# A change to a kernel

A Trainium2 kernel in raw Bass. Each change is traced through the code before it is run; then its result is given, and at the end why.

## The inputs

The reference program's inputs, by name, type and shape:

~~~text
x: float32 [16, 256, 256]
cond_256: float32 [16, 64]
cond_64: float32 [16, 64]
mask_SxS_bk1: bool [256, 256]
L0_cond_input_basis: float32 [64, 256]
L0_cond_mode_to_rank: float32 [64, 64]
L0_cond_output_basis: float32 [64, 256]
L1_cond_Wq: float32 [256, 256]
L1_cond_Wk: float32 [256, 256]
L1_cond_Wv: float32 [256, 256]
L1_cond_Wo: float32 [256, 256]
L1_cond_g1w: float32 [256, 64]
L1_cond_g1b: float32 [256]
L1_cond_b1w: float32 [256, 64]
L1_cond_b1b: float32 [256]
L1_cond_g2w: float32 [256, 64]
L1_cond_g2b: float32 [256]
L1_cond_b2w: float32 [256, 64]
L1_cond_b2b: float32 [256]
L1_cond_gate_w: float32 [1024, 256]
L1_cond_hid_w: float32 [1024, 256]
L1_cond_out_w: float32 [256, 1024]
L2_cond_Wqkv: float32 [768, 256]
L2_cond_bqkv: float32 [768]
L2_cond_Wout: float32 [256, 256]
L2_cond_bout: float32 [256]
L2_cond_Wc1: float32 [256, 320]
L2_cond_bc1: float32 [256]
L2_cond_Wc2: float32 [16, 256]
L2_cond_bc2: float32 [16]
L2_cond_We1: float32 [256, 64]
L2_cond_be1: float32 [256]
L2_cond_We2: float32 [256, 256]
L2_cond_be2: float32 [256]
L2_cond_ln_g: float32 [256]
L2_cond_ln_b: float32 [256]
L3_cond_Wq: float32 [256, 256]
L3_cond_Wk: float32 [256, 256]
L3_cond_Wv: float32 [256, 256]
L3_cond_Wo: float32 [256, 256]
L3_cond_rms_scale: float32 [256]
L3_cond_Wc: float32 [512, 64]
L3_cond_bc: float32 [512]
~~~

## The kernel

This version passes the check below. Parts that the changes do not touch are left out, as marked.

~~~python
from contextlib import ExitStack
import numpy as np
import concourse.bass as bass
from concourse import mybir
F32 = mybir.dt.float32
F32R = mybir.dt.float32r
BF16 = mybir.dt.bfloat16
ALU = mybir.AluOpType
ACT = mybir.ActivationFunctionType
AX = mybir.AxisListType.X
P = 128
NBATCH, S, D = 16, 256, 256
H, HD = 16, 16
TC, DC = S // P, D // P
C = 64
HC = C // 2
CA = C + 1
FF = 1024
FC = FF // P
HG = 4
NG = H // HG
HW = 32
PBUF = 8
LAYERS = (1, 2, 3)
FI = 0.3 * 0.7
BIG = -1e30
SHIFT = 96
SCORE_ROWS, SHIFTED_ROWS = SHIFT, SHIFT + 2
G1, B1, G2, B2, C1, SPEC, RANK, FIELD, SILU = 0, 2, 4, 6, 8, 10, 11, 12, 14
NV = 15
class Event:
    def __init__(self, sem, per):
        self.sem, self.per = sem, per
    def at(self, b, k):
        return b * self.per + k
class Ring:
    def __init__(self, sem, banks, readers):
        self.banks, self.readers, self.uses = banks, readers, list(readers)
        self.full = Event(sem, len(readers))
    def bank(self, use):
        return self.banks[self.uses.index(use) % len(self.banks)]
    def wait_filled(self, eng, b, use):
        eng.wait_ge(self.full.sem, self.full.at(b, self.uses.index(use) + 1))
        return self.bank(use)
    def wait_free(self, pe, b, use):
        u, n = self.uses.index(use), len(self.banks)
        if u >= n:
            event, k = self.readers[self.uses[u - n]]
            pe.wait_ge(event.sem, event.at(b, k))
        else:
            event, _ = self.readers[self.uses[u::n][-1]]
            pe.wait_ge(event.sem, event.at(b, 0))
        return self.bank(use)
def order_of(layer):
    out = []
    def add(side, what, first=0, end=None):
        out.extend((side, what, n) for n in range(first, first + 1 if end is None else end))
    maxima_here = 11 if layer == 1 else H
    maxima_after = {h: 1 for h in range(H - maxima_here, H)} if layer == 1 else {h: 1 + (h == 9) for h in range(1, H)}
    head = lambda *steps: [("head", *step) for step in steps]
    between = {1: {1: head(["cond"]), 4: head(["squares"]), 7: head(["xn"]), 9: head(["xT"]), 11: [("next", "load")]},
               2: {0: head(["stage"]), 3: [("middle", "coh2")], 6: head(["xT"]), 10: head(["q"]), 12: head(["split", 0])},
               3: {0: [("tail", "resid")] + head(["stage"]), 5: [("back", "mod")], 6: head(["xT"]), 10: head(["q"]),
                   12: head(["split", 0])}}[layer]
    add("back", "vectors")
    maxima = 0
    for h in range(H):
        add("back", "probs", h)
        for step in between.get(h, ()):
            add(*step)
        if h % HG == 1 and h > HG:
            add("back", "pv", h // HG - 1)
        add("middle", "smax", maxima, maxima + maxima_after.get(h, 0))
        maxima += maxima_after.get(h, 0)
    assert maxima == maxima_here
    add("back", "pv", NG - 1)
    if layer == 1:
        add("head", "q")
        add("head", "split", 0)
        add("back", "tok")
        add("head", "k")
        add("head", "split", 1)
        add("back", "oT")
        add("head", "v")
        add("back", "wo")
    else:
        add("middle", "max")
        add("head", "k")
        add("head", "split", 1)
        add("back", "tok")
        if layer == 2:
            add("back", "sumv")
        add("head", "v")
        add("back", "oT")
        if layer == 2:
            add("head", "coh1")
        add("back", "wo")
    if layer == 1:
        add("middle", "smax", maxima_here, H - 3)
        add("next", "spec")
        add("middle", "smax", H - 3)
        add("back", "yn")
        add("middle", "smax", H - 2)
        add("next", "rank")
        add("middle", "smax", H - 1)
        add("back", "yT")
        add("middle", "max")
        add("back", "ffn", 0, FC)
        add("back", "down")
    else:
        add("next", "load")
    return out
def cond_resid_kernel(nc, ins, out):
    with ExitStack() as ctx:
        def sb(name, shape, dt=F32):
            return ctx.enter_context(nc.sbuf_tensor(name, shape, dt))
        def sem(name):
            return ctx.enter_context(nc.semaphore(name))
        banks = [ctx.enter_context(nc.psum_tensor(f"bank{i}", [P, 512], F32)) for i in range(8)]
        o_bank = banks[6:8]
        probs = sb("probs", [P, PBUF, TC, S])
        probs_flat = probs[:, :, :, :].rearrange("p h t s -> p (h t s)")
        class Carver:
            def __init__(self, flat):
                self.flat, self.at = flat, 0
            def __call__(self, shape):
                size = int(np.prod(shape[1:]))
                piece = self.flat[0:shape[0], self.at:self.at + size]
                self.at += size
                if len(shape) == 2:
                    return piece
                names = [f"d{i}" for i in range(len(shape) - 1)]
                return piece.rearrange(f"p ({' '.join(names)}) -> p {' '.join(names)}", **dict(zip(names, shape[1:])))
# ... lines 134 to 148 left out
        w_basis = sb("w_basis", [P, DC, C])
        w_outb = sb("w_outb", [C, D])
        w_gate, w_hid = sb("w_gate", [P, DC, FF]), sb("w_hid", [P, DC, FF])
        wqkvo = {1: sb("wqkvo1", [P, 4, DC, D])}
        for n, over in ((2, w_gate), (3, w_hid)):
            wqkvo[n] = over[:, :, :].rearrange("p a (b d) -> p (a b) d", d=D).rearrange("p (m c) d -> p m c d", c=DC)
        w_down = sb("w_down", [P, FC, D])
        w_c1 = sb("w_c1", [P, DC, D])
        w_c2 = sb("w_c2", [P, DC, H])
        bqk = sb("bqk", [P, 4])
        bv_rows, bout_rows = sb("bv_rows", [P, D]), sb("bout_rows", [P, D])
        bc2_rows = sb("bc2_rows", [P, H])
        w_mod = sb("w_mod", [CA, 2 * D])
        rms_rows = sb("rms_rows", [P, D])
# ... lines 163 to 171 left out
        vp = [sb(f"vp{i}", [P, TC, H, HW]) for i in range(2)]
        coh = [sb(f"coh{i}", [P, TC, H]) for i in range(2)]
        cur_f, cur_b = sb("cur_f", [P, NV]), sb("cur_b", [P, NV])
# ... lines 175 to 177 left out
        xt = sb("xt", [P, DC, S])
        qk = sb("qk", [P, 4, S])
        qk_hi, qk_lo = sb("qk_hi", [P, 4, S], F32R), sb("qk_lo", [P, 4, S], F32R)
        rowmax = sb("rowmax", [P, TC, H])
        nm_hi, nm_lo = sb("nm_hi", [H, S], F32R), sb("nm_lo", [H, S], F32R)
        rz = sb("rz", [P, TC, H])
        on = sb("on", [P, TC, D])
        ot = sb("ot", [P, DC, S])
# ... lines 186 to 209 left out
        s_ld0, s_ld = sem("s_ld0"), {n: sem(f"s_ld{n}") for n in LAYERS}
        s_memset = sem("s_memset")
        s_vch, s_pe0, s_act0, s_pool0 = sem("s_vch"), sem("s_pe0"), sem("s_act0"), sem("s_pool0")
        s_setup = sem("s_setup")
        def ev(name, per):
            return Event(sem(name), per)
# ... lines 216 to 219 left out
        th_ok, act1_ok, hm_ok = ev("th_ok", FC), ev("act1_ok", FC), ev("hm_ok", FC)
        c1_ok, zz_ok, ez_ok, coh_ok = ev("c1_ok", DC), ev("zz_ok", 1), ev("ez_ok", 1), ev("coh_ok", 3)
        sumv_ok = ev("sumv_ok", 1)
        rz_coh, on_field, attn2_ok = ev("rz_coh", 1), ev("on_field", TC), ev("attn2_ok", 1)
        rz_some, attn3_ok, sq3, ms3, inv3 = ev("rz_some", 1), ev("attn3_ok", 1), ev("sq3", TC), ev("ms3", 1), ev("inv3", 1)
        mod_full = ev("mod_full", 1)
        mod_l_ok, mod_ok, mod_sum, stored = ev("mod_l_ok", 1), ev("mod_ok", 2), ev("mod_sum", 3), ev("stored", 16)
        class Layer:
            def __init__(self, n):
                self.n = n
                self.cur_f, self.cur_b = ev(f"cur_f{n}", 1), ev(f"cur_b{n}", 1)
                self.staged, self.xt = ev(f"staged{n}", 1), ev(f"xt{n}", DC)
                self.q, self.k, self.vp = ev(f"q{n}", 1), ev(f"k{n}", 1), ev(f"vp{n}", 1)
                self.qk_hi, self.qk_lo, self.stacked = ev(f"qk_hi{n}", 2), ev(f"qk_lo{n}", 2), ev(f"stacked{n}", 16 * 6)
                self.rowmax, self.nm, self.shifted = ev(f"rowmax{n}", H), ev(f"nm{n}", 2), ev(f"shifted{n}", 32)
                self.probs, self.pv, self.o_raw = ev(f"probs{n}", H), ev(f"pv{n}", NG), ev(f"o_raw{n}", 2)
                self.rz, self.on, self.ot, self.x_new = ev(f"rz{n}", TC), ev(f"on{n}", TC), ev(f"ot{n}", 1), ev(f"x_new{n}", 1)
                head = {"spec": (h_spec_ok, 1), "rank": (h_rank_ok, 1), "cond": (x1_ok, 1)} if n == 1 else {}
                head |= {"xT": (self.xt, DC), "q": (self.q, 1), "k": (self.k, 1), "v": (self.vp, 1)}
                if n == 2:
                    head |= {"coh1": (c1_ok, DC), "coh2": (zz_ok, 1)}
                self.head = Ring(sem(f"head_full{n}"), banks[0:2], head)
                middle = {f"s{h}": (self.rowmax, h + 1) for h in range(H)} | {"max": (self.nm, 2)}
                self.middle = Ring(sem(f"middle_full{n}"), banks[2:4], middle)
                back = {f"p{h}": (self.probs, h + 1) for h in range(H)}
                back |= {"tok0": (self.on, 1), "tok1": (self.on, 2), "oT": (self.ot, 1)}
                back |= {"wo": ((y_ok, attn2_ok, attn3_ok)[n - 1], 1)}
                if n == 1:
                    back |= {"yT": (yt_ok, DC)} | {f"ffn{f}": (hm_ok, f + 1) for f in range(FC)} | {"down": (self.x_new, 1)}
                self.back = Ring(sem(f"back_full{n}"), banks[4:6], back)
        lay = {n: Layer(n) for n in LAYERS}
        L3 = lay[3]
        def run_layer(eng, L, step):
            order = order_of(L.n)
            def phase(b, par, *sides):
                for side, what, n in order:
                    if side in sides:
                        ahead = ("tail", "back", "middle", "head", "next").index(side) - 1
                        step(what, n, b + ahead, (par + ahead) % 2)
            phase(-3, 1, "next")
            phase(-2, 0, "head", "next")
            phase(-1, 1, "middle", "head", "next")
            phase(0, 0, "back", "middle", "head", "next")
            phase(1, 1, "tail", "back", "middle", "head", "next")
            with eng.Fori(1, NBATCH // 2 - 2) as j:
                phase(2 * j, 0, "tail", "back", "middle", "head", "next")
                phase(2 * j + 1, 1, "tail", "back", "middle", "head", "next")
            phase(NBATCH - 4, 0, "tail", "back", "middle", "head", "next")
            phase(NBATCH - 3, 1, "tail", "back", "middle", "head")
            phase(NBATCH - 2, 0, "tail", "back", "middle")
            phase(NBATCH - 1, 1, "tail", "back")
            phase(NBATCH, 0, "tail")
        def layer_gate(eng, n):
            if n == 1:
                eng.wait_ge(s_setup, 1)
            else:
                eng.wait_ge(lay[n - 1].x_new.sem, NBATCH)
            eng.wait_ge(s_ld[n], 16 * len(loads[n]))
        def rows(name, n):
            return ins[name].rearrange("(a d) -> a d", a=1).to_broadcast([n, ins[name].shape[0]])
        loads0 = [(ident, "ident"), (raw, "raw"), (raw_t, "raw_t"), (raw_t2, "raw_t2"), (below, "below"), (cond_a, "cond_a"),
                  (cond_w, "cond_w"), (we1, "we1"), (we2, "we2"), (be2, "be2"), (ln_gb, "ln_gb"), (pe_t, "pe_t"),
                  (w_basis, "w_basis"), (w_outb, "w_outb"), (mask_q, "mask_q"), (mask_k, "mask_k"),
                  (bqk, "bqk")]
        loads = {
            1: [(wqkvo[1], "wqkvo1"), (w_gate, "w_gate"), (w_hid, "w_hid"), (w_down, "w_down")],
            2: [(wqkvo[2], "wqkvo2"), (w_c1, "w_c1"), (w_c2, "w_c2"), (bv_rows, "bv"), (bout_rows, "bout"), (bc2_rows, "bc2")],
            3: [(wqkvo[3], "wqkvo3"), (w_mod, "w_mod"), (rms_rows, "rms")],
        }
        mark = {}
        block = ctx.enter_context(nc.Block())
        @block.vector
        def _(dve):
            count = [0]
            def link(a):
                count[0] += 1
                a.then_inc(s_vch, 1)
                dve.wait_ge(s_vch, count[0])
# ... lines 298 to 322 left out
            def eliminate(name):
                link(dve.tensor_copy(gj[:, HC:C], ident[0:HC, 0:HC]))
                for j in range(HC - 1):
                    link(dve.stream_shuffle(gj_row[:], gj[:], mask=[j] * 32))
                    link(dve.reciprocal(gj_c[:, 0:1], gj_row[:, j:j + 1]))
                    link(dve.scalar_tensor_tensor(gj_c[:, 1:2], gj[:, j:j + 1], gj_c[:, 0:1], below[:, j:j + 1], ALU.mult, ALU.mult))
                    link(dve.scalar_tensor_tensor(gj[:], gj_row[:], gj_c[:, 1:2], gj[:], ALU.mult, ALU.add))
                link(dve.tensor_tensor(gj_row[:, 0:HC], gj[:, 0:HC], ident[0:HC, 0:HC], ALU.mult))
                link(dve.tensor_reduce(gj_c[:, 2:3], gj_row[:, 0:HC], AX, ALU.add))
                mark[name] = count[0]
# ... lines 333 to 380 left out
            link(dve.tensor_copy(cvec[:, FIELD:FIELD + TC, :], banks[7][:, 0:TC * NBATCH].rearrange("p (t b) -> p t b", t=TC)))
            dve.wait_ge(s_memset, 19)
            dve.tensor_copy(fs[:, 0:1], fs[:, 1:2]).then_inc(s_setup, 1)
            for n in LAYERS:
                L = lay[n]
                hd, md, bk = L.head, L.middle, L.back
                def step(what, k, b, par):
                    if what == "load":
                        dve.wait_ge(L.xt.sem, L.xt.at(b, 0))
                        if n == 2:
                            dve.wait_ge(c1_ok.sem, c1_ok.at(b, 0))
                        dve.tensor_scalar(cur_f[:], cvec[:, :, b], 1.0, None, ALU.mult).then_inc(L.cur_f.sem, 1)
                    if what == "vectors":
                        if n == 1:
# ... lines 395 to 401 left out
                    if what == "xn":
                        dve.wait_ge(inv1.sem, inv1.at(b, 1))
                        for t in range(TC):
                            dve.tensor_scalar(xn[:, t, :], xres[:, b, t, :], stat[:, 2, t:t + 1], None, ALU.mult).then_inc(xn_ok.sem, 1)
                    if what == "stage":
                        dve.wait_ge(L.xt.sem, L.xt.at(b, 0))
                        dve.tensor_scalar(xn[:], xres[:, b, :, :], 1.0, None, ALU.mult).then_inc(L.staged.sem, 1)
                    if what == "k":
                        dve.wait_ge(L.qk_lo.sem, L.qk_lo.at(b, 0))
                        bank = hd.wait_filled(dve, b, "k")
                        if n == 2:
# ... lines 413 to 417 left out
                    if what == "split":
                        part = slice(DC * k, DC * (k + 1))
                        stands = (L.q, L.k)[k]
                        dve.wait_ge(stands.sem, stands.at(b, 1))
                        if k == 0:
                            dve.wait_ge(L.stacked.sem, L.stacked.at(b, 0))
                        elif not (isinstance(b, int) and b < 2):
                            dve.wait_ge(L.pv.sem, L.pv.at(b - 1, 0))
                        dve.tensor_copy(qk_hi[:, part, :], qk[:, part, :]).then_inc(L.qk_hi.sem, 1)
                    if what == "v" and n == 2:
                        if not (isinstance(b, int) and b < 2):
                            dve.wait_ge(L.pv.sem, L.pv.at(b - 1, 0))
                        bank = hd.wait_filled(dve, b, "v")
                        for t in range(TC):
                            a = dve.tensor_tensor(vp[par][:, t, :, 0:HD], bank[:, t * D:(t + 1) * D].rearrange("p (h d) -> p h d", h=H),
                                                  bv_rows[:, :].rearrange("p (h d) -> p h d", h=H), ALU.add)
                        a.then_inc(L.vp.sem, 1)
                    if what == "coh2":
                        bank = hd.wait_filled(dve, b, "coh2")
# ... lines 437 to 522 left out
                        dve.wait_ge(inv3.sem, inv3.at(b, 1))
                        for t in range(TC):
                            dve.scalar_tensor_tensor(y[:, t, :], y[:, t, :], statb[:, 2, t:t + 1], mod_a[:], ALU.mult, ALU.mult).then_inc(mod_sum.sem, 1)
                layer_gate(dve, n)
                run_layer(dve, L, step)
        @block.sync
        def _(sp):
            for tile, name in loads0:
                sp.dma_start(tile[:], ins[name]).then_inc(s_ld0, 16)
            sp.wait_ge(s_memset, 5)
            sp.dma_start(cvec[0:C, SPEC, :], ins["cond_a"][0:C, :]).then_inc(s_ld0, 16)
            sp.dma_start(cvec[0:C, RANK, :], ins["cond_64t"]).then_inc(s_ld0, 16)
            def load_layer(n):
                for tile, name in loads[n]:
                    src = ins[name]
                    if len(src.shape) == 1:
                        src = rows(name, P)
                    sp.dma_start(tile[:], src).then_inc(s_ld[n], 16)
            load_layer(1)
            for n in LAYERS:
                L = lay[n]
                if n == 2:
                    sp.wait_ge(lay[1].x_new.sem, NBATCH)
                    load_layer(2)
                    load_layer(3)
                def step(what, k, b, par):
                    if what == "load" and n == 1:
                        sp.wait_ge(x1_ok.sem, x1_ok.at(b, 0))
                        sp.wait_ge(s_memset, 1)
                        sp.dma_start(x_in[:], ins["x"][b].rearrange("(t p) d -> p t d", p=P)).then_inc(x_loaded.sem, 16)
                        sp.dma_start(xt_in[:], ins["x_t"][b]).then_inc(x_loaded.sem, 16)
                    if what == "split" and k == 1:
                        def stack(dst, part, first, row):
                            sp.dma_start(dst[HD * row:HD * (row + 1), :, :].bitcast(F32),
                                         part[:, first:first + DC, :].bitcast(F32)).then_inc(L.stacked.sem, 16)
                        sp.wait_ge(L.qk_hi.sem, L.qk_hi.at(b, 2))
                        stack(qs[par], qk_hi, 0, 0)
                        stack(qs[par], qk_hi, 0, 2)
                        stack(ks[par], qk_hi, DC, 0)
                        stack(ks[par], qk_hi, DC, 1)
                        sp.wait_ge(L.qk_lo.sem, L.qk_lo.at(b, 2))
                        stack(qs[par], qk_lo, 0, 1)
                        stack(ks[par], qk_lo, DC, 2)
                    if what == "max":
                        sp.wait_ge(L.nm.sem, L.nm.at(b, 2))
                        for r, part in enumerate((nm_hi, nm_lo)):
                            sp.dma_start(qs[par][SHIFT + r:SHIFT + r + 1, :, :].bitcast(F32),
                                         part[:, :].bitcast(F32)).then_inc(L.shifted.sem, 16)
                    if what == "resid":
                        sp.wait_ge(L3.x_new.sem, L3.x_new.at(b, 1))
                        sp.wait_ge(s_setup, 1)
                        sp.dma_start(out[b].rearrange("(t p) d -> p t d", p=P), xres[:, b, :, :]).then_inc(stored.sem, 16)
                run_layer(sp, L, step)
            sp.wait_ge(stored.sem, 16 * NBATCH)
        @block.gpsimd
        def _(pool):
            clears = [(ones[:], 1.0), (half[:], -0.5), (guard[:], 1e-6), (cvec[:], 0.0), (cvec[C:CA, SILU, :], 1.0)]
            for i in range(2):
                clears += [(qs[i][32:64, :, :].bitcast(F32), 0.0), (qs[i][64:96, :, :].bitcast(F32), 0.0),
                           (ks[i][32:64, :, :].bitcast(F32), 0.0), (ks[i][64:96, :, :].bitcast(F32), 0.0),
                           (ks[i][96:98, :, :].bitcast(F32), 1.0), (vp[i][:, :, :, HD:HW], 0.0), (vp[i][:, :, :, HD:HD + 1], 1.0)]
            assert len(clears) == 19
            for k, (tile, value) in enumerate(clears):
                if k:
                    pool.wait_ge(s_memset, k)
                pool.memset(tile, value).then_inc(s_memset, 1)
            pool.wait_ge(s_memset, len(clears))
            pool.wait_ge(s_vch, mark["var"])
            pool.tensor_tensor(fs[:, 3:4], fs[:, 2:3], half[0:NBATCH, 0:1], ALU.pow).then_inc(s_pool0, 1)
            for name in ("A", "C"):
                pool.wait_ge(s_vch, mark[name])
                pool.tensor_tensor(gj_c[:, 3:4], gj_c[:, 2:3], half[0:HC, 0:1], ALU.pow).then_inc(s_pool0, 1)
            for n in LAYERS:
                L = lay[n]
                def step(what, k, b, par):
                    if what == "squares":
                        rsqrt(b, stat, sq1, ms1, inv1)
                    if what == "split":
                        part = slice(DC * k, DC * (k + 1))
                        pool.wait_ge(L.qk_hi.sem, L.qk_hi.at(b, k + 1))
                        if k == 0:
                            pool.wait_ge(L.stacked.sem, L.stacked.at(b, 0))
                        pool.tensor_tensor(qk_lo[:, part, :], qk[:, part, :], qk_hi[:, part, :], ALU.subtract).then_inc(L.qk_lo.sem, 1)
                    if what == "yn":
                        rsqrt(b, statb, sq2, ms2, inv2)
                        pool.tensor_tensor(xres[:, b, :, :], xres[:, b, :, :], y[:], ALU.add).then_inc(xy_ok.sem, 1)
                    if what == "wo" and n == 2:
                        pool.wait_ge(attn2_ok.sem, attn2_ok.at(b, 1))
                        pool.tensor_tensor(xres[:, b, :, :], xres[:, b, :, :], y[:], ALU.add).then_inc(L.x_new.sem, 1)
                    if what == "resid":
                        pool.wait_ge(mod_sum.sem, mod_sum.at(b, 2))
                        pool.tensor_tensor(y[:], y[:], mod_s[:, :].rearrange("p (a d) -> p a d", a=1).to_broadcast([P, TC, D]), ALU.add)\
                            .then_inc(mod_sum.sem, 1)
                        pool.wait_ge(mod_sum.sem, mod_sum.at(b, 3))
                        pool.tensor_tensor(xres[:, b, :, :], xres[:, b, :, :], y[:], ALU.add).then_inc(L.x_new.sem, 1)
                    if what == "wo" and n == 3:
                        rsqrt(b, statb, sq3, ms3, inv3)
                    if what == "vectors" and n == 3:
                        pool.wait_ge(mod_ok.sem, mod_ok.at(b, 0))
                        pool.wait_ge(L.cur_b.sem, L.cur_b.at(b, 1))
                        pool.tensor_tensor(mod_l[:], ones[0:CA, :], cur_b[0:CA, SILU:SILU + 1].to_broadcast([CA, P]), ALU.mult).then_inc(mod_l_ok.sem, 1)
                def rsqrt(b, st, sq, ms, inv):
                    pool.wait_ge(sq.sem, sq.at(b, TC))
                    pool.tensor_tensor(st[:, 1, :], st[:, 0, :], guard[:], ALU.add).then_inc(ms.sem, 1)
                    pool.wait_ge(ms.sem, ms.at(b, 1))
                    pool.tensor_tensor(st[:, 2, :], st[:, 1, :], half[:], ALU.pow).then_inc(inv.sem, 1)
                layer_gate(pool, n)
                run_layer(pool, L, step)
        @block.scalar
        def _(act):
            act.wait_ge(s_ld0, 16 * (len(loads0) + 2))
            act.activation(th_c[:], cond_a[0:C, :], ACT.Tanh, scale=0.5).then_inc(s_act0, 1)
            act.wait_ge(s_vch, mark["E"])
            act.activation(fld[:, 2, :], banks[6][0:NBATCH, 0:S], ACT.Exp, bias=fs[:, 5:6],
                           accum_out=fs[:, 6:7]).then_inc(s_act0, 1)
            for n in LAYERS:
                L = lay[n]
                hd, md, bk = L.head, L.middle, L.back
                def step(what, k, b, par):
# ... lines 642 to 670 left out
                            a = act.activation(qk[:, 0:DC, :], bank[:, :].rearrange("p (c s) -> p c s", c=DC), ACT.Copy, scale=HD ** -0.5)
                        a.then_inc(L.q.sem, 1)
                    if what == "v" and n != 2:
                        if not (isinstance(b, int) and b < 2):
                            act.wait_ge(L.pv.sem, L.pv.at(b - 1, 0))
                        bank = hd.wait_filled(act, b, "v")
                        act.copy(vp[par][:, :, :, 0:HD], bank[:, :].rearrange("p (t h d) -> p t h d", t=TC, h=H)).then_inc(L.vp.sem, 1)
                    if what == "coh1":
                        bank = hd.wait_filled(act, b, "coh1")
# ... lines 680 to 705 left out
                    if what == "yT":
                        bank = bk.wait_filled(act, b, "yT")
                        for c in range(DC):
                            act.activation(yt[:, c, :], bank[:, c * S:(c + 1) * S], ACT.Identity, scale=cur_b[:, G2 + c:G2 + c + 1],
                                           bias=cur_b[:, B2 + c:B2 + c + 1]).then_inc(yt_ok.sem, 1)
                    if what == "ffn":
                        bank = bk.wait_filled(act, b, f"ffn{k}")
                        act.wait_ge(act1_ok.sem, act1_ok.at(b, max(k - 1, 0)))
                        act.activation(th[:, k % 2, :], bank[:, 0:S], ACT.Tanh, scale=0.5).then_inc(th_ok.sem, 1)
                layer_gate(act, n)
                run_layer(act, L, step)
        @block.tensor
        def _(pe):
            pe.wait_ge(s_ld0, 16 * (len(loads0) + 2))
            for v in range(10):
                pe.matmul(banks[4][:, v * NBATCH:(v + 1) * NBATCH], cond_w[:, v, :], cond_a[:], start=True, stop=True)
# ... lines 722 to 753 left out
            for t in range(TC):
                m = pe.transpose(banks[7][:, t * NBATCH:(t + 1) * NBATCH], fld[:, 1, t * P:(t + 1) * P], ident[0:NBATCH, 0:NBATCH])
            m.then_inc(s_pe0, 1)
            for n in LAYERS:
                L = lay[n]
                hd, md, bk = L.head, L.middle, L.back
                w = wqkvo[n]
                def outputs_first(bank, weights, acts):
                    for c in range(DC):
                        for i in range(DC):
                            m = pe.matmul(bank[:, c * S:(c + 1) * S], weights[:, i, c * P:(c + 1) * P], acts[:, i, :],
                                          start=(i == 0), stop=(i == DC - 1))
                    return m
                def tokens_first(bank, acts, weights, n_in=DC, width=D):
                    for t in range(TC):
                        for i in range(n_in):
                            m = pe.matmul(bank[:, t * width:(t + 1) * width], acts[:, i, t * P:(t + 1) * P], weights[:, i, :],
                                          start=(i == 0), stop=(i == n_in - 1))
                    return m
                def transposes(bank, src):
                    for c in range(DC):
                        for t in range(TC):
                            m = pe.transpose(bank[:, c * S + t * P:c * S + (t + 1) * P], src[:, t, c * P:(c + 1) * P], ident[:])
                    return m
                def step(what, k, b, par):
# ... lines 779 to 794 left out
                    if what == "xT":
                        if n == 1:
                            pe.wait_ge(xn_ok.sem, xn_ok.at(b, 2))
                        else:
                            pe.wait_ge(L.staged.sem, L.staged.at(b, 1))
                        hd.wait_free(pe, b, "xT")
                        transposes(hd.bank("xT"), xn).then_inc(hd.full.sem, 1)
                    if what in ("q", "k"):
                        pe.wait_ge(L.xt.sem, L.xt.at(b, 2))
                        hd.wait_free(pe, b, what)
                        outputs_first(hd.bank(what), w[:, "qk".index(what)], xt).then_inc(hd.full.sem, 1)
                    if what == "v":
                        hd.wait_free(pe, b, "v")
                        tokens_first(hd.bank("v"), xt, w[:, 2]).then_inc(hd.full.sem, 1)
                    if what == "coh1":
                        hd.wait_free(pe, b, "coh1")
# ... lines 811 to 824 left out
                    if what == "max":
                        pe.wait_ge(L.rowmax.sem, L.rowmax.at(b, H))
                        md.wait_free(pe, b, "max")
                        for t in range(TC):
                            m = pe.transpose(md.bank("max")[0:H, t * P:(t + 1) * P], rowmax[:, t, :], ident[:])
                        m.then_inc(md.full.sem, 1)
                    if what == "probs":
                        if k == 0:
                            pe.wait_ge(L.shifted.sem, L.shifted.at(b, 32))
                        bk.wait_free(pe, b, f"p{k}")
                        bank = bk.bank(f"p{k}")
                        for c in range(TC):
                            m = pe.matmul(bank[:, c * S:(c + 1) * S], ks[par][0:SHIFTED_ROWS, k, c * P:(c + 1) * P], qs[par][0:SHIFTED_ROWS, k, :],
# ... lines 838 to 866 left out
                    if what == "oT":
                        done = on_field if n == 2 else L.on
                        pe.wait_ge(done.sem, done.at(b, TC))
                        bk.wait_free(pe, b, "oT")
                        transposes(bk.bank("oT"), on).then_inc(bk.full.sem, 1)
                    if what == "wo":
                        pe.wait_ge(L.ot.sem, L.ot.at(b, 1))
                        bk.wait_free(pe, b, "wo")
                        tokens_first(bk.bank("wo"), ot, w[:, 3]).then_inc(bk.full.sem, 1)
                    if what == "yT":
                        pe.wait_ge(yn_ok.sem, yn_ok.at(b, 2))
                        bk.wait_free(pe, b, "yT")
                        transposes(bk.bank("yT"), yn).then_inc(bk.full.sem, 1)
                    if what == "ffn":
                        if k == 0:
# ... lines 882 to 888 left out
                    if what == "down":
                        bk.wait_free(pe, b, "down")
                        for f in range(FC):
                            if f == FC - 1:
                                pe.wait_ge(hm_ok.sem, hm_ok.at(b, FC))
                            for t in range(TC):
                                m = pe.matmul(bk.bank("down")[:, t * D:(t + 1) * D], hm[:, f, t * P:(t + 1) * P], w_down[:, f, :],
                                              start=(f == 0 and t == 0), stop=(f == FC - 1 and t == TC - 1))
                        m.then_inc(bk.full.sem, 1)
                    if what == "mod":
                        pe.wait_ge(mod_l_ok.sem, mod_l_ok.at(b, 1))
                        pe.wait_ge(L.o_raw.sem, L.o_raw.at(b, 0))
                        pe.matmul(o_bank[1][:, :], mod_l[:], w_mod[:], start=True, stop=True).then_inc(mod_full.sem, 1)
                layer_gate(pe, n)
                run_layer(pe, L, step)
def chunked(a):
    return np.ascontiguousarray(a.reshape(-1, P, a.shape[1]).transpose(1, 0, 2))
def by_dim(a):
    return np.moveaxis(a.reshape(*a.shape[:-1], H // DC, DC, HD), -3, -1).reshape(a.shape)
def position_table():
    pos = np.arange(S, dtype=np.float32)
    inv = np.float32(10000.0) ** np.repeat(np.arange(0, D, 2, dtype=np.float32) / np.float32(D), 2)
    return np.sin(pos[:, None] / inv[None, :]).astype(np.float32)
# ... lines 912 to 943 left out
def kernel(**inputs):
# ... lines 945 to 947 left out
    arrays, ins = {}, {}
    for name, a in layouts({k: np.asarray(a) for k, a in inputs.items()}).items():
        a = np.ascontiguousarray(a)
        arrays[f"in_{name}"] = a
        ins[name] = nc.dram_tensor(f"in_{name}", a.shape, mybir.dt.from_np(a.dtype), kind="ExternalInput").ap()
    out = nc.dram_tensor("out", (NBATCH, S, D), F32, kind="ExternalOutput").ap()
# ... lines 954 to 957 left out
~~~

## The check

Each version is built for the chip and then run in the instruction-level simulator with its race detector on. The run must end, and the outputs must be finite and agree with the reference within bounds. A version can fail by a data race, a semaphore race, a deadlock, NaN or inf, wrong values, a read of memory that it has not written, or a refusal by the build. The simulator fills memory that was never written with NaN and refuses most reads of bytes that still belong to an earlier tile. The race detector takes semaphore waits and drains, with what follows from them, as order. Queue order serves between TensorE's matmuls and transposes, except in the row-tile case below; on another engine it does not order a compute instruction's write after an earlier compute instruction's read, whatever the distance. It also counts as data races, when nothing orders them, two engines on one PSUM bank and 32-partition quadrant, reads included; two matmuls from different row tiles of one tiling mode into one bank and quadrant; and two Pool instructions in which different Q7 cores both read or both write the same 16 partitions, the cores being counted from each operand's start partition. A wait on an engine's compute instruction covers its earlier compute instructions. Most reads of SBUF or PSUM bytes last written under another tensor's name are refused, padding included.

## Change 1, to the kernel above

~~~diff
--- before.py
+++ after.py
@@ -22,6 +22,8 @@
 HW = 32
 PBUF = 8
 LAYERS = (1, 2, 3)
+AHEAD = {"tail": -1, "back": 0, "middle": 1, "head": 2, "next": 3}
+FIRST_ALONE, LAST_ALONE = 2, NBATCH - 4
 FI = 0.3 * 0.7
 BIG = -1e30
 SHIFT = 96
@@ -29,10 +31,12 @@
 G1, B1, G2, B2, C1, SPEC, RANK, FIELD, SILU = 0, 2, 4, 6, 8, 10, 11, 12, 14
 NV = 15
 class Event:
-    def __init__(self, sem, per):
-        self.sem, self.per = sem, per
+    def __init__(self, sem, per, base=0):
+        self.sem, self.per, self.base = sem, per, base
     def at(self, b, k):
-        return b * self.per + k
+        return b * self.per + (k + self.base)
+    def after(self, batches):
+        return Event(self.sem, self.per, self.base + batches * self.per)
 class Ring:
     def __init__(self, sem, banks, readers):
         self.banks, self.readers, self.uses = banks, readers, list(readers)
@@ -110,6 +114,24 @@
     else:
         add("next", "load")
     return out
+def merged(ending, starting):
+    whole = order_of(starting[0][0]) if starting else []
+    anchors = [("probs", h) for h in range(H)] + [("pv", g) for g in range(NG)] + [("tok", 0), ("oT", 0), ("wo", 0)]
+    have = [(what, k) for _, what, k, _ in ending]
+    if not all(a in have for a in anchors):
+        return ending + starting
+    after, rest = {}, list(starting)
+    last = None
+    for side, what, k in whole:
+        if side == "back" and (what, k) in anchors:
+            last = (what, k)
+        elif rest and rest[0][1:3] == (what, k):
+            after.setdefault(last, []).append(rest.pop(0))
+    assert not rest
+    out = after.get(None, [])
+    for step in ending:
+        out = out + [step] + after.get(step[1:3], [])
+    return out
 def cond_resid_kernel(nc, ins, out):
     with ExitStack() as ctx:
         def sb(name, shape, dt=F32):
@@ -149,9 +171,10 @@
         w_basis = sb("w_basis", [P, DC, C])
         w_outb = sb("w_outb", [C, D])
         w_gate, w_hid = sb("w_gate", [P, DC, FF]), sb("w_hid", [P, DC, FF])
-        wqkvo = {1: sb("wqkvo1", [P, 4, DC, D])}
-        for n, over in ((2, w_gate), (3, w_hid)):
-            wqkvo[n] = over[:, :, :].rearrange("p a (b d) -> p (a b) d", d=D).rearrange("p (m c) d -> p m c d", c=DC)
+        wqkvo1 = sb("wqkvo1", [P, 4, DC, D])
+        wqkvo3 = w_hid[:, :, :].rearrange("p a (b d) -> p (a b) d", d=D).rearrange("p (m c) d -> p m c d", c=DC)
+        wqkv = {1: wqkvo1, 2: wqkvo1, 3: wqkvo3}
+        w_out = {1: wqkvo1[:, 3], 2: w_gate[:, :, 0:D], 3: wqkvo3[:, 3]}
         w_down = sb("w_down", [P, FC, D])
         w_c1 = sb("w_c1", [P, DC, D])
         w_c2 = sb("w_c2", [P, DC, H])
@@ -225,15 +248,15 @@
         mod_full = ev("mod_full", 1)
         mod_l_ok, mod_ok, mod_sum, stored = ev("mod_l_ok", 1), ev("mod_ok", 2), ev("mod_sum", 3), ev("stored", 16)
         class Layer:
-            def __init__(self, n):
+            PER_BATCH = {"cur_f": 1, "cur_b": 1, "staged": 1, "xt": DC, "q": 1, "k": 1, "vp": 1, "qk_hi": 2, "qk_lo": 2,
+                         "stacked": 16 * 6, "rowmax": H, "nm": 2, "shifted": 32, "probs": H, "pv": NG, "o_raw": 2,
+                         "rz": TC, "on": TC, "ot": 1, "x_new": 1}
+            def __init__(self, n, before):
                 self.n = n
-                self.cur_f, self.cur_b = ev(f"cur_f{n}", 1), ev(f"cur_b{n}", 1)
-                self.staged, self.xt = ev(f"staged{n}", 1), ev(f"xt{n}", DC)
-                self.q, self.k, self.vp = ev(f"q{n}", 1), ev(f"k{n}", 1), ev(f"vp{n}", 1)
-                self.qk_hi, self.qk_lo, self.stacked = ev(f"qk_hi{n}", 2), ev(f"qk_lo{n}", 2), ev(f"stacked{n}", 16 * 6)
-                self.rowmax, self.nm, self.shifted = ev(f"rowmax{n}", H), ev(f"nm{n}", 2), ev(f"shifted{n}", 32)
-                self.probs, self.pv, self.o_raw = ev(f"probs{n}", H), ev(f"pv{n}", NG), ev(f"o_raw{n}", 2)
-                self.rz, self.on, self.ot, self.x_new = ev(f"rz{n}", TC), ev(f"on{n}", TC), ev(f"ot{n}", 1), ev(f"x_new{n}", 1)
+                for name, per in self.PER_BATCH.items():
+                    self.__dict__[name] = before.__dict__[name].after(NBATCH) if before else ev(name, per)
+                if n == 2:
+                    self.staged = before.staged
                 head = {"spec": (h_spec_ok, 1), "rank": (h_rank_ok, 1), "cond": (x1_ok, 1)} if n == 1 else {}
                 head |= {"xT": (self.xt, DC), "q": (self.q, 1), "k": (self.k, 1), "v": (self.vp, 1)}
                 if n == 2:
@@ -247,45 +270,39 @@
                 if n == 1:
                     back |= {"yT": (yt_ok, DC)} | {f"ffn{f}": (hm_ok, f + 1) for f in range(FC)} | {"down": (self.x_new, 1)}
                 self.back = Ring(sem(f"back_full{n}"), banks[4:6], back)
-        lay = {n: Layer(n) for n in LAYERS}
+        lay = {}
+        for n in LAYERS:
+            lay[n] = Layer(n, lay.get(n - 1))
         L3 = lay[3]
-        def run_layer(eng, L, step):
-            order = order_of(L.n)
-            def phase(b, par, *sides):
-                for side, what, n in order:
-                    if side in sides:
-                        ahead = ("tail", "back", "middle", "head", "next").index(side) - 1
-                        step(what, n, b + ahead, (par + ahead) % 2)
-            phase(-3, 1, "next")
-            phase(-2, 0, "head", "next")
-            phase(-1, 1, "middle", "head", "next")
-            phase(0, 0, "back", "middle", "head", "next")
-            phase(1, 1, "tail", "back", "middle", "head", "next")
-            with eng.Fori(1, NBATCH // 2 - 2) as j:
-                phase(2 * j, 0, "tail", "back", "middle", "head", "next")
-                phase(2 * j + 1, 1, "tail", "back", "middle", "head", "next")
-            phase(NBATCH - 4, 0, "tail", "back", "middle", "head", "next")
-            phase(NBATCH - 3, 1, "tail", "back", "middle", "head")
-            phase(NBATCH - 2, 0, "tail", "back", "middle")
-            phase(NBATCH - 1, 1, "tail", "back")
-            phase(NBATCH, 0, "tail")
-        def layer_gate(eng, n):
-            if n == 1:
-                eng.wait_ge(s_setup, 1)
-            else:
-                eng.wait_ge(lay[n - 1].x_new.sem, NBATCH)
-            eng.wait_ge(s_ld[n], 16 * len(loads[n]))
+        def run_layers(eng, steps_of):
+            steps = {n: steps_of(n) for n in LAYERS}
+            def phase(n, b):
+                return [(n, what, k, b + AHEAD[side]) for side, what, k in order_of(n) if 0 <= b + AHEAD[side] < NBATCH]
+            def run(phase_steps):
+                for n, what, k, b in phase_steps:
+                    steps[n](what, k, b, b % 2)
+            for n in LAYERS:
+                for b in range(-3 if n == 1 else LAST_ALONE - NBATCH, FIRST_ALONE):
+                    run(merged(phase(n - 1, b + NBATCH), phase(n, b)) if n > 1 and b <= 1 else phase(n, b))
+                with eng.Fori(FIRST_ALONE // 2, LAST_ALONE // 2) as j:
+                    for par in range(2):
+                        for side, what, k in order_of(n):
+                            steps[n](what, k, 2 * j + (par + AHEAD[side]), (par + AHEAD[side]) % 2)
+                if n == LAYERS[-1]:
+                    for b in range(LAST_ALONE, NBATCH + 2):
+                        run(phase(n, b))
         def rows(name, n):
             return ins[name].rearrange("(a d) -> a d", a=1).to_broadcast([n, ins[name].shape[0]])
         loads0 = [(ident, "ident"), (raw, "raw"), (raw_t, "raw_t"), (raw_t2, "raw_t2"), (below, "below"), (cond_a, "cond_a"),
                   (cond_w, "cond_w"), (we1, "we1"), (we2, "we2"), (be2, "be2"), (ln_gb, "ln_gb"), (pe_t, "pe_t"),
                   (w_basis, "w_basis"), (w_outb, "w_outb"), (mask_q, "mask_q"), (mask_k, "mask_k"),
                   (bqk, "bqk")]
-        loads = {
-            1: [(wqkvo[1], "wqkvo1"), (w_gate, "w_gate"), (w_hid, "w_hid"), (w_down, "w_down")],
-            2: [(wqkvo[2], "wqkvo2"), (w_c1, "w_c1"), (w_c2, "w_c2"), (bv_rows, "bv"), (bout_rows, "bout"), (bc2_rows, "bc2")],
-            3: [(wqkvo[3], "wqkvo3"), (w_mod, "w_mod"), (rms_rows, "rms")],
-        }
+        loads1 = [(wqkvo1, "wqkvo1"), (w_gate, "w_gate"), (w_hid, "w_hid"), (w_down, "w_down"),
+                  (w_c1, "w_c1"), (w_c2, "w_c2"), (bv_rows, "bv"), (bout_rows, "bout"), (bc2_rows, "bc2"),
+                  (w_mod, "w_mod"), (rms_rows, "rms")]
+        def start_layers(eng):
+            eng.wait_ge(s_setup, 1)
+            eng.wait_ge(s_ld[1], 16 * len(loads1))
         mark = {}
         block = ctx.enter_context(nc.Block())
         @block.vector
@@ -381,11 +398,11 @@
             link(dve.tensor_copy(cvec[:, FIELD:FIELD + TC, :], banks[7][:, 0:TC * NBATCH].rearrange("p (t b) -> p t b", t=TC)))
             dve.wait_ge(s_memset, 19)
             dve.tensor_copy(fs[:, 0:1], fs[:, 1:2]).then_inc(s_setup, 1)
-            for n in LAYERS:
+            def steps_of(n):
                 L = lay[n]
                 hd, md, bk = L.head, L.middle, L.back
                 def step(what, k, b, par):
-                    if what == "load":
+                    if what == "load" and n != 3:
                         dve.wait_ge(L.xt.sem, L.xt.at(b, 0))
                         if n == 2:
                             dve.wait_ge(c1_ok.sem, c1_ok.at(b, 0))
@@ -405,6 +422,7 @@
                             dve.tensor_scalar(xn[:, t, :], xres[:, b, t, :], stat[:, 2, t:t + 1], None, ALU.mult).then_inc(xn_ok.sem, 1)
                     if what == "stage":
                         dve.wait_ge(L.xt.sem, L.xt.at(b, 0))
+                        dve.wait_ge(L.x_new.sem, lay[n - 1].x_new.at(b, 1))
                         dve.tensor_scalar(xn[:], xres[:, b, :, :], 1.0, None, ALU.mult).then_inc(L.staged.sem, 1)
                     if what == "k":
                         dve.wait_ge(L.qk_lo.sem, L.qk_lo.at(b, 0))
@@ -421,11 +439,11 @@
                         dve.wait_ge(stands.sem, stands.at(b, 1))
                         if k == 0:
                             dve.wait_ge(L.stacked.sem, L.stacked.at(b, 0))
-                        elif not (isinstance(b, int) and b < 2):
+                        elif not (isinstance(b, int) and b < 2 and n == 1):
                             dve.wait_ge(L.pv.sem, L.pv.at(b - 1, 0))
                         dve.tensor_copy(qk_hi[:, part, :], qk[:, part, :]).then_inc(L.qk_hi.sem, 1)
                     if what == "v" and n == 2:
-                        if not (isinstance(b, int) and b < 2):
+                        if not (isinstance(b, int) and b < 2 and n == 1):
                             dve.wait_ge(L.pv.sem, L.pv.at(b - 1, 0))
                         bank = hd.wait_filled(dve, b, "v")
                         for t in range(TC):
@@ -523,8 +541,9 @@
                         dve.wait_ge(inv3.sem, inv3.at(b, 1))
                         for t in range(TC):
                             dve.scalar_tensor_tensor(y[:, t, :], y[:, t, :], statb[:, 2, t:t + 1], mod_a[:], ALU.mult, ALU.mult).then_inc(mod_sum.sem, 1)
-                layer_gate(dve, n)
-                run_layer(dve, L, step)
+                return step
+            start_layers(dve)
+            run_layers(dve, steps_of)
         @block.sync
         def _(sp):
             for tile, name in loads0:
@@ -532,20 +551,21 @@
             sp.wait_ge(s_memset, 5)
             sp.dma_start(cvec[0:C, SPEC, :], ins["cond_a"][0:C, :]).then_inc(s_ld0, 16)
             sp.dma_start(cvec[0:C, RANK, :], ins["cond_64t"]).then_inc(s_ld0, 16)
-            def load_layer(n):
-                for tile, name in loads[n]:
-                    src = ins[name]
-                    if len(src.shape) == 1:
-                        src = rows(name, P)
-                    sp.dma_start(tile[:], src).then_inc(s_ld[n], 16)
-            load_layer(1)
-            for n in LAYERS:
+            for tile, name in loads1:
+                src = ins[name]
+                if len(src.shape) == 1:
+                    src = rows(name, P)
+                sp.dma_start(tile[:], src).then_inc(s_ld[1], 16)
+            def steps_of(n):
                 L = lay[n]
-                if n == 2:
-                    sp.wait_ge(lay[1].x_new.sem, NBATCH)
-                    load_layer(2)
-                    load_layer(3)
                 def step(what, k, b, par):
+                    if what == "load" and n == 2 and isinstance(b, int) and b == 0:
+                        sp.wait_ge(L.vp.sem, L.vp.at(0, 0))
+                        sp.dma_start(wqkvo1[:, 0:3], ins["wqkvo2"][:, 0:3]).then_inc(s_ld[2], 16)
+                    if what == "vectors" and n == 2 and isinstance(b, int) and b == 0:
+                        sp.wait_ge(hm_ok.sem, hm_ok.at(NBATCH, 0))
+                        sp.dma_start(w_out[2], ins["wqkvo2"][:, 3]).then_inc(s_ld[3], 16)
+                        sp.dma_start(wqkvo3, ins["wqkvo3"]).then_inc(s_ld[3], 16)
                     if what == "load" and n == 1:
                         sp.wait_ge(x1_ok.sem, x1_ok.at(b, 0))
                         sp.wait_ge(s_memset, 1)
@@ -572,7 +592,8 @@
                         sp.wait_ge(L3.x_new.sem, L3.x_new.at(b, 1))
                         sp.wait_ge(s_setup, 1)
                         sp.dma_start(out[b].rearrange("(t p) d -> p t d", p=P), xres[:, b, :, :]).then_inc(stored.sem, 16)
-                run_layer(sp, L, step)
+                return step
+            run_layers(sp, steps_of)
             sp.wait_ge(stored.sem, 16 * NBATCH)
         @block.gpsimd
         def _(pool):
@@ -592,7 +613,7 @@
             for name in ("A", "C"):
                 pool.wait_ge(s_vch, mark[name])
                 pool.tensor_tensor(gj_c[:, 3:4], gj_c[:, 2:3], half[0:HC, 0:1], ALU.pow).then_inc(s_pool0, 1)
-            for n in LAYERS:
+            def steps_of(n):
                 L = lay[n]
                 def step(what, k, b, par):
                     if what == "squares":
@@ -626,8 +647,9 @@
                     pool.tensor_tensor(st[:, 1, :], st[:, 0, :], guard[:], ALU.add).then_inc(ms.sem, 1)
                     pool.wait_ge(ms.sem, ms.at(b, 1))
                     pool.tensor_tensor(st[:, 2, :], st[:, 1, :], half[:], ALU.pow).then_inc(inv.sem, 1)
-                layer_gate(pool, n)
-                run_layer(pool, L, step)
+                return step
+            start_layers(pool)
+            run_layers(pool, steps_of)
         @block.scalar
         def _(act):
             act.wait_ge(s_ld0, 16 * (len(loads0) + 2))
@@ -635,7 +657,7 @@
             act.wait_ge(s_vch, mark["E"])
             act.activation(fld[:, 2, :], banks[6][0:NBATCH, 0:S], ACT.Exp, bias=fs[:, 5:6],
                            accum_out=fs[:, 6:7]).then_inc(s_act0, 1)
-            for n in LAYERS:
+            def steps_of(n):
                 L = lay[n]
                 hd, md, bk = L.head, L.middle, L.back
                 def step(what, k, b, par):
@@ -671,7 +693,7 @@
                             a = act.activation(qk[:, 0:DC, :], bank[:, :].rearrange("p (c s) -> p c s", c=DC), ACT.Copy, scale=HD ** -0.5)
                         a.then_inc(L.q.sem, 1)
                     if what == "v" and n != 2:
-                        if not (isinstance(b, int) and b < 2):
+                        if not (isinstance(b, int) and b < 2 and n == 1):
                             act.wait_ge(L.pv.sem, L.pv.at(b - 1, 0))
                         bank = hd.wait_filled(act, b, "v")
                         act.copy(vp[par][:, :, :, 0:HD], bank[:, :].rearrange("p (t h d) -> p t h d", t=TC, h=H)).then_inc(L.vp.sem, 1)
@@ -712,8 +734,9 @@
                         bank = bk.wait_filled(act, b, f"ffn{k}")
                         act.wait_ge(act1_ok.sem, act1_ok.at(b, max(k - 1, 0)))
                         act.activation(th[:, k % 2, :], bank[:, 0:S], ACT.Tanh, scale=0.5).then_inc(th_ok.sem, 1)
-                layer_gate(act, n)
-                run_layer(act, L, step)
+                return step
+            start_layers(act)
+            run_layers(act, steps_of)
         @block.tensor
         def _(pe):
             pe.wait_ge(s_ld0, 16 * (len(loads0) + 2))
@@ -754,10 +777,10 @@
             for t in range(TC):
                 m = pe.transpose(banks[7][:, t * NBATCH:(t + 1) * NBATCH], fld[:, 1, t * P:(t + 1) * P], ident[0:NBATCH, 0:NBATCH])
             m.then_inc(s_pe0, 1)
-            for n in LAYERS:
+            def steps_of(n):
                 L = lay[n]
                 hd, md, bk = L.head, L.middle, L.back
-                w = wqkvo[n]
+                w = wqkv[n]
                 def outputs_first(bank, weights, acts):
                     for c in range(DC):
                         for i in range(DC):
@@ -797,10 +820,17 @@
                             pe.wait_ge(xn_ok.sem, xn_ok.at(b, 2))
                         else:
                             pe.wait_ge(L.staged.sem, L.staged.at(b, 1))
+                        if n > 1 and isinstance(b, int) and b == 0:
+                            pe.wait_ge(L.k.sem, L.k.at(0, 0))
+                            pe.wait_ge(L.vp.sem, L.vp.at(0, 0))
+                            if n == 3:
+                                pe.wait_ge(zz_ok.sem, zz_ok.at(NBATCH, 0))
                         hd.wait_free(pe, b, "xT")
                         transposes(hd.bank("xT"), xn).then_inc(hd.full.sem, 1)
                     if what in ("q", "k"):
                         pe.wait_ge(L.xt.sem, L.xt.at(b, 2))
+                        if n == 2 and isinstance(b, int) and b == 0:
+                            pe.wait_ge(s_ld[2], 16)
                         hd.wait_free(pe, b, what)
                         outputs_first(hd.bank(what), w[:, "qk".index(what)], xt).then_inc(hd.full.sem, 1)
                     if what == "v":
@@ -831,6 +861,11 @@
                     if what == "probs":
                         if k == 0:
                             pe.wait_ge(L.shifted.sem, L.shifted.at(b, 32))
+                        if n > 1 and isinstance(b, int) and b == 0 and k < 2:
+                            if n == 2:
+                                pe.wait_ge(L.x_new.sem, L.x_new.at(0, 0))
+                            else:
+                                pe.wait_ge(attn2_ok.sem, attn2_ok.at(NBATCH, 0))
                         bk.wait_free(pe, b, f"p{k}")
                         bank = bk.bank(f"p{k}")
                         for c in range(TC):
@@ -871,8 +906,10 @@
                         transposes(bk.bank("oT"), on).then_inc(bk.full.sem, 1)
                     if what == "wo":
                         pe.wait_ge(L.ot.sem, L.ot.at(b, 1))
+                        if n == 2 and isinstance(b, int) and b == 0:
+                            pe.wait_ge(s_ld[3], 32)
                         bk.wait_free(pe, b, "wo")
-                        tokens_first(bk.bank("wo"), ot, w[:, 3]).then_inc(bk.full.sem, 1)
+                        tokens_first(bk.bank("wo"), ot, w_out[n]).then_inc(bk.full.sem, 1)
                     if what == "yT":
                         pe.wait_ge(yn_ok.sem, yn_ok.at(b, 2))
                         bk.wait_free(pe, b, "yT")
@@ -899,8 +936,9 @@
                         pe.wait_ge(mod_l_ok.sem, mod_l_ok.at(b, 1))
                         pe.wait_ge(L.o_raw.sem, L.o_raw.at(b, 0))
                         pe.matmul(o_bank[1][:, :], mod_l[:], w_mod[:], start=True, stop=True).then_inc(mod_full.sem, 1)
-                layer_gate(pe, n)
-                run_layer(pe, L, step)
+                return step
+            start_layers(pe)
+            run_layers(pe, steps_of)
 def chunked(a):
     return np.ascontiguousarray(a.reshape(-1, P, a.shape[1]).transpose(1, 0, 2))
 def by_dim(a):
~~~

### Trace

1. The hunks, in order:
 - Constants `AHEAD`, `FIRST_ALONE=2`, `LAST_ALONE=12`.
 - `Event` gets a `base` and `after`.
 - `merged` interleaves the end of one layer with the start of the next.
 - Weights: layer 2's q, k, v go into `wqkvo1`, its output weight into `w_gate[:, :, 0:D]`, layer 3's into `w_hid`.
 - `Layer` shares its semaphores across layers.
 - `run_layers` replaces `run_layer` and the layer gates; `loads1` takes the small constants.
 - DVE: no layer 3 "load", a wait on `x_new` in "stage", the `b < 2` guards limited to layer 1.
 - SP: two late weight loads.
 - PE: waits at batch 0 in xT, q/k, probs and wo.

2. Trip counts. Layer 1 runs phases -3..1, then `Fori(1, 6)` covers 2..11. For n=2, b runs -4..1, paired with layer 1 phases 12..17. Phase 15 has back 15; phases 16 and 17 are empty for layers 1 and 2. Layer 3 closes with 12..17, where phase 16 holds tail 15. Every batch occurs once per side, and 16 is even, so parities continue.

3. Event bases. `rowmax` for layer 2, batch 0, k=1 is 256+1. `staged` has no layer 1 increment, which `self.staged = before.staged` handles. Are the other 19 names incremented in every layer? For `cur_b` and `rz` the increment lines are left out (395-401, 437-522). Layer 3's `cur_f` gets no increments, and lines where it could be read (642-670) are left out too. These stay unresolved.

4. Weight loads. In phase -3 SP waits `vp >= 16`, which follows layer 1's v of batch 15, the last reader of `wqkvo1[:, 0:3]`. PE waits `s_ld[2] >= 16` before q. In phase 0 SP waits `hm_ok >= 128`, so all gate and hidden matmuls are done; `w_out[2]` is [128,2,256] and `wqkvo3` holds 4*2*256 = 2048 elements per partition, as `w_hid` does. PE waits `s_ld[3] >= 32` at wo, ahead of layer 3's q. Wo of layer 1 reads only slot 3. This closes.

5. Head banks. Layer 1 ends with k in bank 1 and v in bank 0; PE's waits `L.k.at(0,0)` = 16 and `L.vp.at(0,0)` = 16 cover both. Layer 2 ends with coh1 in bank 0 and coh2 in bank 1; `zz_ok.at(NBATCH,0)` = 16 covers them. Coh2 of batch 15 is after probs 3 in phase 14, and layer 3's xT is after probs 6, so that wait can be met.

6. Back banks. Layer 1 has 30 uses: ffn7 (28) in bank 4, down (29) in bank 5. Layer 2's probs 0 waits `x_new >= 16`, which follows both. For layer 3, bank 4 ends with oT (`ot >= 32` in `wait_free`), bank 5 with wo (`attn2_ok >= 16`). Middle banks repeat the same 17 uses, with `nm` and `rowmax` carrying bases. No conflict here.

7. Shared semaphores with changing writers. `vp` is raised by ACT, then DVE, then ACT. DVE's 17th increment follows PE's v, which follows PE's `vp >= 16`. The next handover is likewise through 32. `x_new` in layer 2 follows the probs gate. No ambiguous wait is found.

8. `xn`, `xt`, `qs`/`ks`. Stage for layer 2 waits `xt >= 32`, so the transposes of batch 15 have read `xn`. Split 1 for batch 0 of layer 2 waits `pv.at(-1,0)` = 64-4 = 60, so batch 14 is finished with parity 0. That also frees `vp[0]` from its pv readers.

9. Does pv cover every reader of `vp[par]`? Layer 2's order is "tok", then `add("back", "sumv")`, then `add("head", "v")`. In phase b, sumv belongs to batch b and v to batch b+2: the same parity, hence the same `vp` half. DVE's v waits `pv.at(b + 1, 0)` in those terms, which covers pv of batch b but not a later PE instruction. Within layer 2 of the passing version, PE's issue order is enough to put sumv before the overwrite: v follows sumv, and the wait on v's `full` increment covers the earlier sumv.

10. Now `merged` for layers 2 and 3 at b=-2: ending is layer 2 phase 14, starting has head 0 of layer 3. The anchors are probs, pv, tok, oT and wo; sumv is not among them. In layer 3's own order, v stands after tok and before oT, so `after[("tok",0)]` holds it. The loop `out = out + [step] + after.get(step[1:3], [])` puts it directly after tok. The merged sequence is: tok (layer 2, batch 14), v (layer 3, batch 0), sumv (layer 2, batch 14).

11. Run it. PE issues v of layer 3, raising `head_full3`. ACT in v waits `pv >= 128-4 = 124`, met once batch 14's pv is done, then waits for that bank, then writes `act.copy(vp[par][:, :, :, 0:HD], ...)` into `vp[0]`. PE issues sumv of batch 14 only after v. ACT's two waits concern instructions before sumv, so nothing orders ACT's write after sumv's reads. At b=-1 the same happens to batch 15 and `vp[1]`. PE and ACT are independent streams, and the Trainium overview page says only semaphores order them.

12. Does sumv read `vp`? Its PE body is in the left-out lines 838-866. The printed evidence is its name, `sumv_ok`, its place in the layer that adds a value sum, and its place ahead of v. A wait inside sumv could not close the gap either: it would delay the read, not ACT's write.

13. Remaining places. Layer 1 has no sumv, so the first seam lacks this fault. Layer 2's coh1 comes after oT and ahead of wo's load in the merged order. `cur_f` in layer 2 waits `c1_ok` and `xt`. Pool's `y` use at the seams is behind `x_new` or left-out DVE lines.

14. Ranking. The step 11 inversion is present on every schedule and is unordered for the detector, provided sumv reads `vp`. It should be reported as a race between ACT's `vp` write and PE's sumv read, before wrong sums are compared. The unseen increments of step 3 are a weaker risk of a hang. The forecast is a data race at the seam from layer 2 to layer 3.

Verdict before the run: it fails with a data race (chance of passing: 22 in 100).

### Result

The version failed with a data race.

~~~text
RaceCondition: Single-core race (core 0)
WRITE(vp0) without proper synchronization with prior op READ(vp0) which is PE instruction #5188, but this WRITE is only synchronized with PE instructions through #5187.
Prior Instruction I-11243 :  PE Matmult wait:S[o_raw]>=61 out=[dt.float32@bank6_set:[[512, 128], [1, 256]]] in=[dt.float32@vp0_set:[[1024, 128], [32, 16], [1, 16]], dt.float32@ones_set:[[128, 128], [1, 128]]] start_tensor_calc=True stop_tensor_calc=False tile_size=(128, 128) tile_position=(0, 0) 
Current Instruction I-6512 : ACT TensorCopy wait:S[head_full3]>=4 out=[dt.float32@vp0_set:[[1024, 128], [32, 32], [1, 16]]] in=[dt.float32@bank1_set:[[512, 128], [1, 512]]]  update:S[vp]++1
~~~

## Trying a fix

Steps 10 and 11 found it. The Matmult reading `vp0` and `ones` is sumv, PE #5188; its `o_raw` 61 is layer 2, batch 14. ACT's copy waits `head_full3` 4, layer 3's v, covering PE through #5187. `merged` must place that v after sumv.

~~~diff
--- before.py
+++ after.py
@@ -129,4 +129,6 @@
             after.setdefault(last, []).append(rest.pop(0))
     assert not rest
+    if ("sumv", 0) in have:
+        after[("sumv", 0)] = after.pop(("tok", 0), [])
     out = after.get(None, [])
     for step in ending:
~~~

Layer 3's v now follows sumv at batches 14 and 15, as layer 2's own v does, so ACT's wait on `head_full3` covers the reads of `vp`. Only the v steps move, alike on every engine, and nothing in sumv should need layer 3's v. Layer 1 has no sumv, so its seam is untouched. The remaining risk is a fault hidden later: the unseen `cur_f` and `cur_b` lines, or another buffer in layer 3. Chance of passing: 77 in 100.

The patched version passed the check.

The pass bears out that `v` ahead of `sumv` was the fault; the patched version was not run on a chip. It cures it: both seam phases take layer 2's own order, through ACT's existing wait on `v`. Given up is PE issuing layer 3's `v` ahead of `sumv` there. The bodies of `sumv` are left out, so the forecast that they need nothing from that `v` was a guess; the run met no deadlock.

## Why change 1 failed

The rule, from the check's text, is that a wait on an engine's compute instruction covers its earlier compute instructions; by itself it does not cover later ones. In the passing kernel `layer_gate` held ACT's layer 3 until `x_new` reached NBATCH. A chip could be harmed (not run): the Trainium architecture page says the engines run in parallel and synchronize only through semaphores, and here ACT can overwrite values that `sumv` has yet to read.

The trace in hindsight. The forecast was right. Steps 9 to 11 decided it; the recounts 124, 60, 128 and 32 hold.

One slip: step 1 says "two late weight loads", but the code issues three `dma_start` calls, in two blocks.

Step 12 rested on left-out lines for the read by `sumv`; the message settles it by printing `vp0_set` and `ones_set` as inputs. Step 3's doubts about `cur_b`, `rz` and layer 3's `cur_f` also rested on left-out lines; the patched version leaves those lines as they are and it passed, so in the simulator they do not hang. Step 3 named too few: the lines that raise `xt`, `k`, `rowmax`, `nm`, `probs`, `pv`, `o_raw`, `on` and `ot`, and layer 1's `x_new`, are left out as well. Step 11's second case, batch 15 and `vp[1]`, is not in the message; the patch covers it too, since `merged` also builds the phase at b = -1.

To carry over. When a change drops a gate between two layers and interleaves their steps, check each use of a shared buffer against the next overwrite by another engine: the overwrite must be ordered after that use, by a wait on it, for a compute use by a wait on a later compute instruction of its engine, or through other waits or drains. The dropped gate, or the step's old place in its engine's order, may have been what gave that order.
